# A change to a kernel

A Trainium2 kernel in raw Bass. Each change is traced through the code before it is run; then its result is given, and at the end why.

## The kernel

This version passes the check below. Parts that the changes do not touch are left out, as marked.

~~~python
from contextlib import ExitStack
import concourse.bass as bass
from concourse import mybir
F32 = mybir.dt.float32
F32R = mybir.dt.float32r
ALU = mybir.AluOpType
ACT = mybir.ActivationFunctionType
AX = mybir.AxisListType
def metaformer_kernel(nc, x, w_d, w_u, w_r, w_l, router_w, router_b, expert_w, expert_b, out):
    B, C, H, W = x.shape
    TAPS = w_d.shape[-1]
    E = expert_w.shape[0]
    P = 2 * C
    HP, WP = H // 2, W // 2
    SH = TAPS // 2 + 1
    SHIFTS = [0, -1, 1, -2, 2]
    TAPE = TAPS + 1
    G = 2
    BG = B // G
    REG = B * W
    NV, NH = BG * WP, HP * BG
    CH = 4
    BC = B // CH
    NC = REG // CH
    TN = 128
    TILES = -(-REG // TN)
    TAIL = REG - (TILES - 1) * TN
    NG = TILES * 2
    BIG = 1.0e30
    ctx = ExitStack()
    with ctx:
        def sb(name, shape, dt=F32):
            return ctx.enter_context(nc.sbuf_tensor(name, shape, dt))
        def sem(name):
            return ctx.enter_context(nc.semaphore(name))
# ... lines 36 to 39 left out
        parts = sb("parts", [P, 2 * 2 * REG], F32R)
        nwv = SH * P
        vw = parts[:, 0:4 * nwv].rearrange("p (k l s m) -> p k l s m", k=2, l=2, s=SH)
        NPAD = BG * (WP + 2)
        carry = parts[:, 4 * nwv:4 * nwv + 2 * G * NPAD].rearrange("p (l g b w) -> p l g b w", l=2, g=G, b=BG)
        tok = parts[:, :].rearrange("p (s l n) -> p s l n", s=2, l=2)
        NSM = NG * E
        scratch = sb("scratch", [P, 2 * E * P + 9 * NSM])
# ... lines 48 to 50 left out
        gated = scratch[:, 0:2 * E * P].rearrange("p (a e m) -> p a e m", a=2, e=E)
        sm = scratch[:, 2 * E * P:].rearrange("p (k n e) -> p k n e", k=9, e=E)
        logit, hit, first, rest, second, gate1, gate2 = (sm[:, k] for k in range(7))
        gate = [sm[:, 7], sm[:, 8]]
        late = sb("late", [P, REG])
        hw = late[:, 0:2 * nwv].rearrange("p (k s m) -> p k s m", k=2, s=SH)
        logit_c = late[0:2 * E, :]
        kbuf = sb("kbuf", [P, G, HP, BG])
        sq = sb("sq", [P, 2, NC])
        lnv = sb("lnv", [P, 2, NC])
        rstd = sb("rstd", [P, 2, NC])
        xn = sb("xn", [P, 1, NC])
        ident = sb("ident", [P, P])
        mean_w = sb("mean_w", [P, P])
        center_w = sb("center_w", [P, P])
        eps_c = sb("eps_c", [P, 2])
        rank_w = sb("rank_w", [P, NG, E])
        ew = sb("ew", [P, E * C + E])
        eb = sb("eb", [P, E * C + E])
        em = sb("em", [P, 2, E * C], F32R)
        rm_f = sb("rm_f", [P, P])
        rm = sb("rm", [P, 2, P], F32R)
        best = sb("best", [P, 6, NG])
        banks = [ctx.enter_context(nc.psum_tensor(f"bank{i}", [P, 512], F32)) for i in range(8)]
        CONV = [0, 1]
        CEN, VAR = [2, 3], [4, 5]
        OUTS = [[0, 1], [2, 3]]
        TCEN, AUX = 4, 5
        SUM = [6, 7]
        s_wraw = sem("s_wraw")
        s_eraw = sem("s_eraw")
        s_x = [sem("s_x0"), sem("s_x1")]
# ... lines 83 to 91 left out
        s_em = sem("s_em")
# ... lines 93 to 107 left out
        s_t = sem("s_t")
        s_d2 = sem("s_d2")
        s_sq2 = sem("s_sq2")
        s_v2 = sem("s_v2")
        s_ln2 = sem("s_ln2")
        s_r2 = sem("s_r2")
        s_xn2 = sem("s_xn2")
        s_th = sem("s_th")
        s_tl = sem("s_tl")
        s_lg = sem("s_lg")
        s_lc = sem("s_lc")
        s_lt = sem("s_lt")
        s_sm = sem("s_sm")
        s_ex = sem("s_ex")
        s_p = sem("s_p")
        s_g = sem("s_g")
        s_ps = sem("s_ps")
        s_y = sem("s_y")
        s_o = sem("s_o")
        s_out = sem("s_out")
        block = ctx.enter_context(nc.Block())
        def pair_view(dram, j, q):
            return dram.rearrange("b c (j q) w -> q j c b w", q=2)[q, j]
        @block.sync
        def _(sp):
            def load(j, slot):
                for q in range(2):
                    sp.dma_start(x_in[q * C:(q + 1) * C, slot], pair_view(x, j, q)).then_inc(s_x[slot], 16)
            load(0, 0)
            load(1, 1)
            with sp.Fori(1, HP // 2) as i:
                for slot in range(2):
                    sp.wait_ge(s_d, 2 * CH * i - CH + CH * slot)
                    load(2 * i + slot, slot)
            for slot in range(2):
                sp.wait_ge(s_d, CH * (HP - 1 + slot))
                load(slot, slot)
            def store(j):
                sp.wait_ge(s_o, 2 + TILES * (j + 1))
                for q in range(2):
                    sp.dma_start(pair_view(out, j, q), cols[q * C:(q + 1) * C, j]).then_inc(s_out, 16)
            with sp.Fori(0, HP // 2 - 1) as i:
                for slot in range(2):
                    sp.wait_ge(s_t, CH * (2 * i + slot + 1))
                    load(2 * i + slot + 2, slot)
                    store(2 * i + slot)
            store(HP - 2)
            store(HP - 1)
            sp.wait_ge(s_out, HP * 32)
        @block.gpsimd
        def _(pool):
            nc.gpsimd.memset(ident[:, :], 0.0).then_inc(s_id0, 1)
            pool.wait_ge(s_id0, 1)
            nc.gpsimd.affine_select(out=ident[:, :], in_=ident[:, :], compare_op=ALU.not_equal, fill=1.0,
                                    base=0, pattern=[[-1, P]], channel_multiplier=1).then_inc(s_id, 1)
            def residual(j, slot, c):
                t = cols[:, j, c * BC:(c + 1) * BC]
                nc.gpsimd.tensor_tensor(t, t, x_in[:, slot, c * BC:(c + 1) * BC], ALU.add).then_inc(s_t, 1)
            def pair_sums(n, par):
                pool.wait_ge(s_g, 2 * n + 2 + 4)
                nc.gpsimd.tensor_tensor(gated[:, par, 0:4], gated[:, par, 0:4], gated[:, par, 4:8], ALU.add).then_inc(s_ps, 1)
                pool.wait_ge(s_ps, 2 * n + 1)
                nc.gpsimd.tensor_tensor(gated[:, par, 0:2], gated[:, par, 0:2], gated[:, par, 2:4], ALU.add).then_inc(s_ps, 1)
            def region(j, slot, tiles, tokens, nj, nslot, visit):
                for p in range(TILES):
                    if tokens and p in (0, 1, 3, 5):
                        if p == 0:
                            pool.wait_ge(s_x[nslot], 32 * (HP // 2 + visit))
                        residual(nj, nslot, (p + 1) // 2)
                    if tiles:
                        pair_sums(TILES * j + p, (TILES * slot + p) % 2)
            for g in range(G):
                pool.wait_ge(s_cb[g], 2 * W - 2)
            region(None, None, False, True, 0, 0, 1)
            region(0, 0, True, True, 1, 1, 1)
            with pool.Fori(1, HP // 2) as i:
                region(2 * i - 1, 1, True, True, 2 * i, 0, i + 1)
                region(2 * i, 0, True, True, 2 * i + 1, 1, i + 1)
            region(HP - 1, 1, True, False, None, None, None)
        SMN = 19
        NCST = 4 + E + 2 + 1
        @block.scalar
        def _(act):
# ... lines 191 to 270 left out
            def copy_back(u, w):
                for g in range(G):
                    act.wait_ge(s_k[g], u + 1)
                    act.activation(cols[:, :, g * BG:(g + 1) * BG, w], kbuf[:, g], ACT.Copy).then_inc(s_cb[g], 1)
# ... lines 275 to 279 left out
            def norm_square(j, c):
                act.wait_ge(s_d2, CH * j + c + 1)
                act.activation(sq[:, 0], banks[TCEN][:, 0:NC], ACT.Square).then_inc(s_sq2, 1)
            def norm_std(j, c):
                n = CH * j + c
                act.wait_ge(s_v2, n + 1)
                act.wait_ge(s_xn2, n)
                act.activation(lnv[:, 0], banks[AUX][:, 0:NC], ACT.Ln, bias=eps_c[:, 1:2]).then_inc(s_ln2, 1)
                act.wait_ge(s_ln2, n + 1)
                act.activation(rstd[:, 0], lnv[:, 0], ACT.Exp, scale=-0.5).then_inc(s_r2, 1)
            def round_tokens(j, slot, c):
                act.wait_ge(s_xn2, CH * j + c + 1)
                act.activation(tok[:, slot, 0, c * NC:(c + 1) * NC], xn[:, 0], ACT.Identity,
                               bias=1.0).then_inc(s_th, 1)
            def take_logits(j, c):
                act.wait_ge(s_lg, CH * j + c + 1)
                act.activation(logit_c[:, c * NC:(c + 1) * NC], banks[AUX][0:2 * E, 0:NC], ACT.Copy).then_inc(s_lc, 1)
            def exponential(j):
                act.wait_ge(s_sm, SMN * j + 12)
                act.activation(best[:, 3], best[:, 2], ACT.Exp).then_inc(s_ex, 1)
            def tokens(j, slot, reused):
                for c in range(CH):
                    if c == 0:
                        norm_square(j, 0)
                        norm_std(j, 0)
                        if reused:
                            act.wait_ge(s_p, 2 * TILES * (j - 1))
                    round_tokens(j, slot, c)
                    if c < CH - 1:
                        norm_square(j, c + 1)
                    take_logits(j, c)
                    if c < CH - 1:
                        norm_std(j, c + 1)
                exponential(j)
            tokens(0, 0, False)
            tokens(1, 1, False)
            with act.Fori(1, HP // 2) as i:
                for slot in range(2):
                    tokens(2 * i + slot, slot, True)
        @block.vector
        def _(dve):
            nc.vector.memset(best[:, :, :], 0.0).then_inc(s_xn, 2)
            nc.vector.memset(tape, 0.0).then_inc(s_tape0, 1)
            nc.vector.memset(parts[:, 4 * nwv:4 * nwv + 2 * G * NPAD].bitcast(F32), 0.0).then_inc(s_tape0, 1)
            nc.vector.memset(rm_f[:, :], 0.0).then_inc(s_g, 4)
            nc.vector.memset(lnv[:, 0, 0:1], 0.0).then_inc(s_o, 2)
            nc.vector.memset(lnv[:, 0, 1:2], 0.0).then_inc(s_tra, 1)
            for g in range(G):
                nc.vector.memset(lnv[:, 1, g:g + 1], 0.0).then_inc(s_cb[g], 1)
            for q in range(2):
                for a in range(2):
# ... lines 331 to 363 left out
            dve.wait_ge(s_eraw, 6 * 16)
            nc.vector.tensor_tensor(ew[:, 0:E * C], ew[:, 0:E * C], banks[0][:, 0:E * C], ALU.subtract).then_inc(s_em, 1)
            nc.vector.tensor_tensor(ew[:, E * C:], ew[:, E * C:], banks[1][:, 0:E], ALU.subtract).then_inc(s_em, 1)
            dve.wait_ge(s_em, 2)
            nc.vector.scalar_tensor_tensor(ew[:, :], eb[:, :], 1.0 / C, ew[:, :], ALU.mult, ALU.add).then_inc(s_em, 1)
            dve.wait_ge(s_em, 3)
            dve.wait_ge(s_g, 4)
            nc.vector.tensor_copy(em[:, 0], ew[:, 0:E * C]).then_inc(s_em, 1)
            for q in range(2):
                nc.vector.tensor_copy(rm_f[q * C:(q + 1) * C, q * E:(q + 1) * E], ew[q * C:(q + 1) * C, E * C:]).then_inc(s_em, 1)
            dve.wait_ge(s_em, 6)
            nc.vector.tensor_tensor(em[:, 1], ew[:, 0:E * C], em[:, 0].bitcast(F32), ALU.subtract).then_inc(s_em, 1)
            nc.vector.tensor_copy(rm[:, 0], rm_f[:, :]).then_inc(s_em, 1)
            dve.wait_ge(s_em, 8)
            nc.vector.tensor_tensor(rm[:, 1], rm_f[:, :], rm[:, 0].bitcast(F32), ALU.subtract).then_inc(s_em, 1)
            for g in range(G):
                dve.wait_ge(s_h[g], 1)
                nc.vector.tensor_tensor(carry[:, 1, g, :, 1:WP + 1], rows[:, 0, g * BG:(g + 1) * BG],
                                        carry[:, 0, g, :, 1:WP + 1].bitcast(F32),
                                        ALU.subtract).then_inc(s_l[g], 1)
            def down_step(t, g, between):
                row = rows[:, t, g * BG:(g + 1) * BG]
# ... lines 386 to 425 left out
            PM = 2 * G
# ... lines 427 to 467 left out
            def flat(j):
                return cols[:, j].rearrange("p b w -> p (b w)")
            def normalise(j, c):
                n = CH * j + c
                dve.wait_ge(s_r2, n + 1)
                if c > 0:
                    dve.wait_ge(s_tl, n)
                nc.vector.tensor_tensor(xn[:, 0], banks[TCEN][:, 0:NC], rstd[:, 0], ALU.mult).then_inc(s_xn2, 1)
            def second_part(j, slot, c):
                dve.wait_ge(s_th, CH * j + c + 1)
                nc.vector.scalar_tensor_tensor(tok[:, slot, 1, c * NC:(c + 1) * NC], xn[:, 0], 1.0,
                                               tok[:, slot, 0, c * NC:(c + 1) * NC].bitcast(F32),
                                               ALU.add, ALU.subtract).then_inc(s_tl, 1)
            def spread(v):
                return v.unsqueeze(2).to_broadcast([P, NG, E])
            m1, m2, gap, ex, den, idx = (best[:, k] for k in range(6))
            def softmax_steps(j, slot):
                v = nc.vector
                return [
                    lambda: v.tensor_copy(logit, banks[AUX][:, 0:NSM].rearrange("p (n e) -> p n e", e=E)),
                    lambda: v.tensor_reduce(m1, logit, AX.X, ALU.max),
                    lambda: v.tensor_tensor(hit, logit, spread(m1), ALU.is_equal),
                    lambda: v.tensor_tensor(hit, hit, rank_w[:, :, :], ALU.mult),
                    lambda: v.tensor_reduce(idx, hit, AX.X, ALU.max),
                    lambda: v.tensor_tensor(first, rank_w[:, :, :], spread(idx), ALU.is_equal),
                    lambda: v.scalar_tensor_tensor(rest, first, -BIG, logit, ALU.mult, ALU.add),
                    lambda: v.tensor_reduce(m2, rest, AX.X, ALU.max),
                    lambda: v.tensor_tensor(hit, rest, spread(m2), ALU.is_equal),
                    lambda: v.tensor_tensor(hit, hit, rank_w[:, :, :], ALU.mult),
                    lambda: v.tensor_reduce(idx, hit, AX.X, ALU.max),
                    lambda: v.tensor_tensor(gap, m2, m1, ALU.subtract),
                    lambda: v.tensor_tensor(second, rank_w[:, :, :], spread(idx), ALU.is_equal),
                    lambda: v.tensor_scalar(den, ex, 1.0, None, ALU.add),
                    lambda: v.reciprocal(m1, den),
                    lambda: v.tensor_tensor(gate1, first, spread(m1), ALU.mult),
                    lambda: v.scalar_tensor_tensor(gate2, second, 1.0, spread(ex), ALU.mult, ALU.mult),
                    lambda: v.tensor_tensor(gate2, gate2, spread(m1), ALU.mult),
                    lambda: v.tensor_tensor(gate[slot], gate1, gate2, ALU.add),
                ]
            def softmax(j, slot, lo, hi):
                steps = softmax_steps(j, slot)
                for k in range(lo, hi):
                    if k == 0:
                        dve.wait_ge(s_lt, j + 1)
                    elif k == 13:
                        dve.wait_ge(s_ex, j + 1)
                    if k > 0:
                        dve.wait_ge(s_sm, SMN * j + k)
                    steps[k]().then_inc(s_sm, 1)
            def gate_tile(j, slot, p, before):
                n, par = TILES * j + p, (TILES * slot + p) % 2
                if p == 0:
                    dve.wait_ge(s_sm, SMN * (j + 1))
                if p >= 2 or before:
                    dve.wait_ge(s_y, n - 1)
                for q in range(2):
                    dve.wait_ge(s_p, 2 * n + q + 1)
                    src = banks[OUTS[par][q]][:, 0:E * C].rearrange("p (e c) -> p e c", e=E)
                    scl = gate[slot][:, 2 * p + q].unsqueeze(2).to_broadcast([P, E, C])
                    nc.vector.tensor_tensor(gated[:, par, :, q * C:(q + 1) * C], src, scl, ALU.mult).then_inc(s_g, 1)
            def add_out(j, slot, p):
                n, par = TILES * j + p, (TILES * slot + p) % 2
                width, off = (TN, 0) if p < TILES - 1 else (TAIL, TN - TAIL)
                dst = flat(j)[:, p * TN:p * TN + width]
                dve.wait_ge(s_y, n + 1)
                nc.vector.tensor_tensor(dst, banks[SUM[par]][:, off:off + width], dst, ALU.add).then_inc(s_o, 1)
            def add_behind(j, slot, p, before):
                if p >= 2:
                    add_out(j, slot, p - 2)
                elif before:
                    add_out(j - 1, 1 - slot, TILES + p - 2)
            def region(j, slot, tiles, tokens, nj, nslot, before):
                for p in range(TILES):
                    if tokens and p in (2, 4, 6, 8):
                        normalise(nj, p // 2 - 1)
                    if tiles:
                        gate_tile(j, slot, p, before)
                        add_behind(j, slot, p, before)
                    if tokens:
                        if p in (2, 4, 6, 8):
                            second_part(nj, nslot, p // 2 - 1)
                        if p >= TILES - 3:
                            k = p - (TILES - 3)
                            softmax(nj, nslot, (0, 6, 13)[k], (6, 13, SMN)[k])
            region(None, None, False, True, 0, 0, False)
            region(0, 0, True, True, 1, 1, False)
            with dve.Fori(1, HP // 2) as i:
                region(2 * i - 1, 1, True, True, 2 * i, 0, True)
                region(2 * i, 0, True, True, 2 * i + 1, 1, True)
            region(HP - 1, 1, True, False, None, None, True)
# ... lines 558 to 560 left out
        def _(pe):
# ... lines 562 to 642 left out
            def center_tokens(j, c):
                n = CH * j + c
                pe.wait_ge(s_t, n + 1)
                pe.wait_ge(s_xn2, n)
                mm(banks[TCEN][:, 0:NC], center_w[:, :],
                   cols[:, j, c * BC:(c + 1) * BC].rearrange("p b w -> p (b w)"),
                   start=True, stop=True).then_inc(s_d2, 1)
            def variance_tokens(j, c, first):
                n = CH * j + c
                pe.wait_ge(s_sq2, n + 1)
                if c > 0:
                    pe.wait_ge(s_lc, n)
                elif not first:
                    pe.wait_ge(s_sm, SMN * (j - 1) + 1)
                mm(banks[AUX][:, 0:NC], mean_w[:, :], sq[:, 0], start=True, stop=True).then_inc(s_v2, 1)
            def logits(j, slot, c):
                n = CH * j + c
                pe.wait_ge(s_tl, n + 1)
                span = slice(c * NC, (c + 1) * NC)
                mm(banks[AUX][:, 0:NC], rm[:, 0], tok[:, slot, 0, span], start=True, stop=False)
                mm(banks[AUX][:, 0:NC], rm[:, 1], tok[:, slot, 0, span], start=False, stop=False)
                mm(banks[AUX][:, 0:NC], rm[:, 0], tok[:, slot, 1, span], start=False, stop=True).then_inc(s_lg, 1)
            def tile_lo(p):
                return min(p * TN, REG - TN)
            def turn_logits(j):
                pe.wait_ge(s_lc, CH * (j + 1))
                for p in range(TILES):
                    last = mm(banks[AUX][:, 2 * E * p:2 * E * (p + 1)], logit_c[:, tile_lo(p):tile_lo(p) + TN],
                              ident[0:2 * E, 0:2 * E], start=True, stop=True)
                last.then_inc(s_lt, 1)
            def experts(j, slot, p):
                n, par = TILES * j + p, (TILES * slot + p) % 2
                span = slice(tile_lo(p), tile_lo(p) + TN)
                pe.wait_ge(s_g, 2 * n + 2)
                for a, b in ((0, 0), (0, 1), (1, 0)):
                    for q in range(2):
                        half = slice(q * C, (q + 1) * C)
                        last = mm(banks[OUTS[par][q]][:, 0:E * C], tok[half, slot, a, span], em[half, b],
                                  start=(a, b) == (0, 0), stop=(a, b) == (1, 0))
                        if (a, b) == (1, 0):
                            last.then_inc(s_p, 1)
            def sum_experts(n, par):
                pe.wait_ge(s_ps, 2 * n + 2)
                pe.wait_ge(s_o, n + 1)
                for e in range(2):
                    last = mm(banks[SUM[par]][:, 0:TN], gated[:, par, e], ident[:, :],
                              start=e == 0, stop=e == 1, is_transpose=True)
                last.then_inc(s_y, 1)
            def region(j, slot, tiles, tokens, nj, nslot, before, first):
                for p in range(TILES):
                    if tokens and p in (3, 5, 7, 9):
                        logits(nj, nslot, p // 2 - 1)
                    if tiles:
                        experts(j, slot, p)
                        if p >= 2 or before:
                            sum_experts(TILES * j + p - 2, (TILES * slot + p) % 2)
                    if tokens:
                        if p in (0, 2, 4, 6):
                            center_tokens(nj, p // 2)
                        if p in (1, 3, 5, 7):
                            variance_tokens(nj, p // 2, first)
                        if p == 10:
                            turn_logits(nj)
            pe.wait_ge(s_em, 9)
            region(None, None, False, True, 0, 0, False, True)
            region(0, 0, True, True, 1, 1, False, False)
            with pe.Fori(1, HP // 2) as i:
                region(2 * i - 1, 1, True, True, 2 * i, 0, True, False)
                region(2 * i, 0, True, True, 2 * i + 1, 1, True, False)
            region(HP - 1, 1, True, False, None, None, True, False)
            sum_experts(TILES * HP - 2, 0)
            sum_experts(TILES * HP - 1, 1)
_INS = ['x', 'L0_conv_w_d', 'L0_conv_w_u', 'L0_conv_w_r', 'L0_conv_w_l',
        'L0_ffn_router_w', 'L0_ffn_router_b', 'L0_ffn_expert_w', 'L0_ffn_expert_b']
def kernel(**inputs):
    import numpy as np
    import concourse.bacc as bacc
    from concourse.bass_utils import run_bass_kernel_spmd
    nc = bacc.Bacc("TRN2", target_bir_lowering=False, num_devices=1)
    arrays, args = {}, []
    for name in _INS:
        a = np.ascontiguousarray(inputs[name])
        arrays[name] = a
        args.append(nc.dram_tensor(name, a.shape, mybir.dt.from_np(a.dtype), kind="ExternalInput").ap())
    shape = arrays['x'].shape
    args.append(nc.dram_tensor("result", shape, F32, kind="ExternalOutput").ap())
    metaformer_kernel(nc, *args)
    r = run_bass_kernel_spmd(nc, [arrays], core_ids=[0])
    return r.results[0]["result"]
~~~

## The check

Each version is built for the chip and then run in the instruction-level simulator with its race detector on. The run must end, and the outputs must be finite and agree with the reference within bounds. A version can fail by a data race, a semaphore race, a deadlock, NaN or inf, wrong values, a read of memory that it has not written, or a refusal by the build. The simulator fills memory that was never written with NaN and refuses most reads of bytes that still belong to an earlier tile. The race detector takes semaphore waits and drains, with what follows from them, as order. Queue order serves between TensorE's matmuls and transposes, except in the row-tile case below; on another engine it does not order a compute instruction's write after an earlier compute instruction's read, whatever the distance. It also counts as data races, when nothing orders them, two engines on one PSUM bank and 32-partition quadrant, reads included; two matmuls from different row tiles of one tiling mode into one bank and quadrant; and two Pool instructions in which different Q7 cores both read or both write the same 16 partitions, the cores being counted from each operand's start partition. A wait on an engine's compute instruction covers its earlier compute instructions. Most reads of SBUF or PSUM bytes last written under another tensor's name are refused, padding included.

## Change 1, to the kernel above

~~~diff
--- before.py
+++ after.py
@@ -42,19 +42,19 @@
         vw = parts[:, 0:4 * nwv].rearrange("p (k l s m) -> p k l s m", k=2, l=2, s=SH)
         NPAD = BG * (WP + 2)
         carry = parts[:, 4 * nwv:4 * nwv + 2 * G * NPAD].rearrange("p (l g b w) -> p l g b w", l=2, g=G, b=BG)
-        tok = parts[:, :].rearrange("p (s l n) -> p s l n", s=2, l=2)
+        tok = parts[:, :].rearrange("p (s q n) -> p s q n", s=2, q=2)
         NSM = NG * E
         scratch = sb("scratch", [P, 2 * E * P + 9 * NSM])
         raw_w = scratch[:, 0:4 * C * TAPS].rearrange("p (k n) -> p k n", k=4)
         tape = act_buf[:, (HP * REG - 4 * C * TAPE):].rearrange("p (k t c) -> p k t c", k=4, t=TAPE)
         new_row = scratch[:, 0:2 * 2 * G * NV].rearrange("p (a q g n) -> p a q g n", a=2, q=2, g=G)
-        gated = scratch[:, 0:2 * E * P].rearrange("p (a e m) -> p a e m", a=2, e=E)
         sm = scratch[:, 2 * E * P:].rearrange("p (k n e) -> p k n e", k=9, e=E)
         logit, hit, first, rest, second, gate1, gate2 = (sm[:, k] for k in range(7))
         gate = [sm[:, 7], sm[:, 8]]
-        late = sb("late", [P, REG])
+        late = sb("late", [P, SH * 2 * P])
         hw = late[:, 0:2 * nwv].rearrange("p (k s m) -> p k s m", k=2, s=SH)
-        logit_c = late[0:2 * E, :]
+        gated = [scratch[:, 0:E * P], scratch[:, E * P:2 * E * P], late[:, 0:E * P]]
+        gated = [g.rearrange("p (e m) -> p e m", e=E) for g in gated]
         kbuf = sb("kbuf", [P, G, HP, BG])
         sq = sb("sq", [P, 2, NC])
         lnv = sb("lnv", [P, 2, NC])
@@ -68,15 +68,27 @@
         ew = sb("ew", [P, E * C + E])
         eb = sb("eb", [P, E * C + E])
         em = sb("em", [P, 2, E * C], F32R)
-        rm_f = sb("rm_f", [P, P])
-        rm = sb("rm", [P, 2, P], F32R)
+        rm = sb("rm", [P, 2, E], F32R)
         best = sb("best", [P, 6, NG])
         banks = [ctx.enter_context(nc.psum_tensor(f"bank{i}", [P, 512], F32)) for i in range(8)]
         CONV = [0, 1]
         CEN, VAR = [2, 3], [4, 5]
         OUTS = [[0, 1], [2, 3]]
-        TCEN, AUX = 4, 5
-        SUM = [6, 7]
+        TLN = [4, 7]
+        LOG = 5
+        SUM = [banks[6][:, 0:TN], banks[6][:, 256:256 + TN]]
+        ACT_TILES = (0, 2, 4, 6, 7, 8, 9, 11)
+        SEQ = 2 * TILES
+        def gates(engine, j, p, q):
+            mine = [(a, b) for a in range(TILES) for b in range(2) if (a in ACT_TILES and b == 1) == (engine == "act")]
+            return len(mine) * j + sum(m <= (p, q) for m in mine)
+        def stage(slot, p):
+            return gated[(TILES * slot + p) % 3]
+        def stage_age(slot, p):
+            k = TILES * slot + p
+            return next(d for d in range(1, SEQ) if (k - d) % SEQ % 3 == k % 3)
+        def later(n):
+            return not isinstance(n, int) or n > 0
         s_wraw = sem("s_wraw")
         s_eraw = sem("s_eraw")
         s_x = [sem("s_x0"), sem("s_x1")]
@@ -114,13 +126,12 @@
         s_xn2 = sem("s_xn2")
         s_th = sem("s_th")
         s_tl = sem("s_tl")
-        s_lg = sem("s_lg")
-        s_lc = sem("s_lc")
         s_lt = sem("s_lt")
         s_sm = sem("s_sm")
         s_ex = sem("s_ex")
         s_p = sem("s_p")
         s_g = sem("s_g")
+        s_ga = sem("s_ga")
         s_ps = sem("s_ps")
         s_y = sem("s_y")
         s_o = sem("s_o")
@@ -146,13 +157,17 @@
                 sp.wait_ge(s_o, 2 + TILES * (j + 1))
                 for q in range(2):
                     sp.dma_start(pair_view(out, j, q), cols[q * C:(q + 1) * C, j]).then_inc(s_out, 16)
-            with sp.Fori(0, HP // 2 - 1) as i:
+            def reload(j, slot):
+                sp.wait_ge(s_t, CH * (j - 1))
+                load(j, slot)
+            reload(2, 0)
+            with sp.Fori(0, HP // 2 - 2) as i:
                 for slot in range(2):
-                    sp.wait_ge(s_t, CH * (2 * i + slot + 1))
-                    load(2 * i + slot + 2, slot)
+                    reload(2 * i + slot + 3, 1 - slot)
                     store(2 * i + slot)
-            store(HP - 2)
-            store(HP - 1)
+            reload(HP - 1, 1)
+            for j in range(HP - 4, HP):
+                store(j)
             sp.wait_ge(s_out, HP * 32)
         @block.gpsimd
         def _(pool):
@@ -163,28 +178,36 @@
             def residual(j, slot, c):
                 t = cols[:, j, c * BC:(c + 1) * BC]
                 nc.gpsimd.tensor_tensor(t, t, x_in[:, slot, c * BC:(c + 1) * BC], ALU.add).then_inc(s_t, 1)
-            def pair_sums(n, par):
-                pool.wait_ge(s_g, 2 * n + 2 + 4)
-                nc.gpsimd.tensor_tensor(gated[:, par, 0:4], gated[:, par, 0:4], gated[:, par, 4:8], ALU.add).then_inc(s_ps, 1)
-                pool.wait_ge(s_ps, 2 * n + 1)
-                nc.gpsimd.tensor_tensor(gated[:, par, 0:2], gated[:, par, 0:2], gated[:, par, 2:4], ALU.add).then_inc(s_ps, 1)
-            def region(j, slot, tiles, tokens, nj, nslot, visit):
+            def pair_sums(j, slot, p):
+                pool.wait_ge(s_g, gates("dve", j, p, 1))
+                if p in ACT_TILES:
+                    pool.wait_ge(s_ga, gates("act", j, p, 1))
+                buf = stage(slot, p)
+                nc.gpsimd.tensor_tensor(buf[:, 0:4], buf[:, 0:4], buf[:, 4:8], ALU.add).then_inc(s_ps, 1)
+            def region(j, slot, ahead, visit):
                 for p in range(TILES):
-                    if tokens and p in (0, 1, 3, 5):
-                        if p == 0:
-                            pool.wait_ge(s_x[nslot], 32 * (HP // 2 + visit))
-                        residual(nj, nslot, (p + 1) // 2)
-                    if tiles:
-                        pair_sums(TILES * j + p, (TILES * slot + p) % 2)
+                    if ahead is not None and p in (6, 8, 10, 12):
+                        if p == 6:
+                            pool.wait_ge(s_x[slot], 32 * (HP // 2 + visit))
+                        residual(ahead, slot, p // 2 - 3)
+                    if j is not None:
+                        pair_sums(j, slot, p)
             for g in range(G):
                 pool.wait_ge(s_cb[g], 2 * W - 2)
-            region(None, None, False, True, 0, 0, 1)
-            region(0, 0, True, True, 1, 1, 1)
-            with pool.Fori(1, HP // 2) as i:
-                region(2 * i - 1, 1, True, True, 2 * i, 0, i + 1)
-                region(2 * i, 0, True, True, 2 * i + 1, 1, i + 1)
-            region(HP - 1, 1, True, False, None, None, None)
+            region(None, 0, 0, 1)
+            region(None, 1, 1, 1)
+            region(0, 0, 2, 2)
+            with pool.Fori(1, HP // 2 - 1) as i:
+                region(2 * i - 1, 1, 2 * i + 1, i + 1)
+                region(2 * i, 0, 2 * i + 2, i + 2)
+            region(HP - 3, 1, HP - 1, HP // 2)
+            region(HP - 2, 0, None, None)
+            region(HP - 1, 1, None, None)
         SMN = 19
+        GAP_STEP = 12
+        STEP_AT = [(7, 1), (7, 2), (8, 0), (8, 1), (8, 2), (9, 0), (9, 1), (9, 2), (10, 0), (10, 1), (10, 2),
+                   (10, 2), (11, 0), (11, 1), (11, 1), (11, 2), (11, 2), (12, 0), (12, 1)]
+        EXP_TILE = STEP_AT[GAP_STEP - 1][0] + 1
         NCST = 4 + E + 2 + 1
         @block.scalar
         def _(act):
@@ -279,49 +302,69 @@
                 copy_back(u, w)
             def norm_square(j, c):
                 act.wait_ge(s_d2, CH * j + c + 1)
-                act.activation(sq[:, 0], banks[TCEN][:, 0:NC], ACT.Square).then_inc(s_sq2, 1)
+                act.activation(sq[:, c % 2], banks[TLN[c % 2]][:, 0:NC], ACT.Square).then_inc(s_sq2, 1)
             def norm_std(j, c):
                 n = CH * j + c
                 act.wait_ge(s_v2, n + 1)
-                act.wait_ge(s_xn2, n)
-                act.activation(lnv[:, 0], banks[AUX][:, 0:NC], ACT.Ln, bias=eps_c[:, 1:2]).then_inc(s_ln2, 1)
+                act.activation(lnv[:, c % 2], banks[TLN[1 - c % 2]][:, 0:NC], ACT.Ln, bias=eps_c[:, 1:2]).then_inc(s_ln2, 1)
                 act.wait_ge(s_ln2, n + 1)
-                act.activation(rstd[:, 0], lnv[:, 0], ACT.Exp, scale=-0.5).then_inc(s_r2, 1)
-            def round_tokens(j, slot, c):
+                act.activation(rstd[:, c % 2], lnv[:, c % 2], ACT.Exp, scale=-0.5).then_inc(s_r2, 1)
+            def first_part(j, slot, c):
                 act.wait_ge(s_xn2, CH * j + c + 1)
-                act.activation(tok[:, slot, 0, c * NC:(c + 1) * NC], xn[:, 0], ACT.Identity,
-                               bias=1.0).then_inc(s_th, 1)
-            def take_logits(j, c):
-                act.wait_ge(s_lg, CH * j + c + 1)
-                act.activation(logit_c[:, c * NC:(c + 1) * NC], banks[AUX][0:2 * E, 0:NC], ACT.Copy).then_inc(s_lc, 1)
+                if c == 0 and later(j - 1):
+                    act.wait_ge(s_p, 2 * TILES * (j - 1))
+                for q in range(2):
+                    half = slice(q * C, (q + 1) * C)
+                    act.activation(tok[half, slot, q, c * NC:(c + 1) * NC], xn[half, 0], ACT.Identity,
+                                   bias=1.0).then_inc(s_th, 1)
             def exponential(j):
-                act.wait_ge(s_sm, SMN * j + 12)
+                act.wait_ge(s_sm, SMN * j + GAP_STEP)
                 act.activation(best[:, 3], best[:, 2], ACT.Exp).then_inc(s_ex, 1)
-            def tokens(j, slot, reused):
-                for c in range(CH):
-                    if c == 0:
-                        norm_square(j, 0)
-                        norm_std(j, 0)
-                        if reused:
-                            act.wait_ge(s_p, 2 * TILES * (j - 1))
-                    round_tokens(j, slot, c)
-                    if c < CH - 1:
-                        norm_square(j, c + 1)
-                    take_logits(j, c)
-                    if c < CH - 1:
-                        norm_std(j, c + 1)
-                exponential(j)
-            tokens(0, 0, False)
-            tokens(1, 1, False)
-            with act.Fori(1, HP // 2) as i:
-                for slot in range(2):
-                    tokens(2 * i + slot, slot, True)
+            def gate_odd(j, slot, p):
+                n = TILES * j + p
+                act.wait_ge(s_sm, SMN * (j + 1))
+                if later(n - stage_age(slot, p) + 1):
+                    act.wait_ge(s_y, n - stage_age(slot, p) + 1)
+                act.wait_ge(s_p, 2 * n + 2)
+                for e in range(E):
+                    last = act.activation(stage(slot, p)[:, e, C:P], banks[OUTS[(TILES * slot + p) % 2][1]][:, e * C:(e + 1) * C],
+                                          ACT.Copy, scale=gate[slot][:, 2 * p + 1, e:e + 1])
+                last.then_inc(s_ga, 1)
+            def region(j, slot, now, ahead):
+                for p in range(TILES):
+                    if now is not None:
+                        if p in (1, 3, 5):
+                            first_part(now, 1 - slot, (p + 1) // 2)
+                        if p in (1, 3):
+                            norm_square(now, (p + 3) // 2)
+                        if p in (0, 2, 4):
+                            norm_std(now, p // 2 + 1)
+                        if p == EXP_TILE:
+                            exponential(now)
+                    if ahead is not None:
+                        if p == 10:
+                            norm_square(ahead, 0)
+                        if p == 11:
+                            norm_std(ahead, 0)
+                        if p == 12:
+                            first_part(ahead, slot, 0)
+                            norm_square(ahead, 1)
+                    if j is not None and p in ACT_TILES:
+                        gate_odd(j, slot, p)
+            region(None, 0, None, 0)
+            region(None, 1, 0, 1)
+            region(0, 0, 1, 2)
+            with act.Fori(1, HP // 2 - 1) as i:
+                region(2 * i - 1, 1, 2 * i, 2 * i + 1)
+                region(2 * i, 0, 2 * i + 1, 2 * i + 2)
+            region(HP - 3, 1, HP - 2, HP - 1)
+            region(HP - 2, 0, HP - 1, None)
+            region(HP - 1, 1, None, None)
         @block.vector
         def _(dve):
             nc.vector.memset(best[:, :, :], 0.0).then_inc(s_xn, 2)
             nc.vector.memset(tape, 0.0).then_inc(s_tape0, 1)
             nc.vector.memset(parts[:, 4 * nwv:4 * nwv + 2 * G * NPAD].bitcast(F32), 0.0).then_inc(s_tape0, 1)
-            nc.vector.memset(rm_f[:, :], 0.0).then_inc(s_g, 4)
             nc.vector.memset(lnv[:, 0, 0:1], 0.0).then_inc(s_o, 2)
             nc.vector.memset(lnv[:, 0, 1:2], 0.0).then_inc(s_tra, 1)
             for g in range(G):
@@ -367,15 +410,11 @@
             dve.wait_ge(s_em, 2)
             nc.vector.scalar_tensor_tensor(ew[:, :], eb[:, :], 1.0 / C, ew[:, :], ALU.mult, ALU.add).then_inc(s_em, 1)
             dve.wait_ge(s_em, 3)
-            dve.wait_ge(s_g, 4)
             nc.vector.tensor_copy(em[:, 0], ew[:, 0:E * C]).then_inc(s_em, 1)
-            for q in range(2):
-                nc.vector.tensor_copy(rm_f[q * C:(q + 1) * C, q * E:(q + 1) * E], ew[q * C:(q + 1) * C, E * C:]).then_inc(s_em, 1)
-            dve.wait_ge(s_em, 6)
+            nc.vector.tensor_copy(rm[:, 0], ew[:, E * C:]).then_inc(s_em, 1)
+            dve.wait_ge(s_em, 5)
             nc.vector.tensor_tensor(em[:, 1], ew[:, 0:E * C], em[:, 0].bitcast(F32), ALU.subtract).then_inc(s_em, 1)
-            nc.vector.tensor_copy(rm[:, 0], rm_f[:, :]).then_inc(s_em, 1)
-            dve.wait_ge(s_em, 8)
-            nc.vector.tensor_tensor(rm[:, 1], rm_f[:, :], rm[:, 0].bitcast(F32), ALU.subtract).then_inc(s_em, 1)
+            nc.vector.tensor_tensor(rm[:, 1], ew[:, E * C:], rm[:, 0].bitcast(F32), ALU.subtract).then_inc(s_em, 1)
             for g in range(G):
                 dve.wait_ge(s_h[g], 1)
                 nc.vector.tensor_tensor(carry[:, 1, g, :, 1:WP + 1], rows[:, 0, g * BG:(g + 1) * BG],
@@ -470,21 +509,24 @@
             def normalise(j, c):
                 n = CH * j + c
                 dve.wait_ge(s_r2, n + 1)
-                if c > 0:
-                    dve.wait_ge(s_tl, n)
-                nc.vector.tensor_tensor(xn[:, 0], banks[TCEN][:, 0:NC], rstd[:, 0], ALU.mult).then_inc(s_xn2, 1)
+                if later(n):
+                    dve.wait_ge(s_tl, 2 * n)
+                nc.vector.tensor_tensor(xn[:, 0], banks[TLN[c % 2]][:, 0:NC], rstd[:, c % 2], ALU.mult).then_inc(s_xn2, 1)
             def second_part(j, slot, c):
-                dve.wait_ge(s_th, CH * j + c + 1)
-                nc.vector.scalar_tensor_tensor(tok[:, slot, 1, c * NC:(c + 1) * NC], xn[:, 0], 1.0,
-                                               tok[:, slot, 0, c * NC:(c + 1) * NC].bitcast(F32),
-                                               ALU.add, ALU.subtract).then_inc(s_tl, 1)
+                dve.wait_ge(s_th, 2 * (CH * j + c + 1))
+                span = slice(c * NC, (c + 1) * NC)
+                for q in range(2):
+                    half, other = slice(q * C, (q + 1) * C), slice((1 - q) * C, (2 - q) * C)
+                    nc.vector.scalar_tensor_tensor(tok[other, slot, q, span], xn[half, 0], 1.0,
+                                                   tok[half, slot, q, span].bitcast(F32),
+                                                   ALU.add, ALU.subtract).then_inc(s_tl, 1)
             def spread(v):
                 return v.unsqueeze(2).to_broadcast([P, NG, E])
             m1, m2, gap, ex, den, idx = (best[:, k] for k in range(6))
             def softmax_steps(j, slot):
                 v = nc.vector
                 return [
-                    lambda: v.tensor_copy(logit, banks[AUX][:, 0:NSM].rearrange("p (n e) -> p n e", e=E)),
+                    lambda: v.tensor_reduce(logit, banks[LOG][:, 0:2 * NSM].rearrange("p (n l e) -> p n e l", l=2, e=E), AX.X, ALU.add),
                     lambda: v.tensor_reduce(m1, logit, AX.X, ALU.max),
                     lambda: v.tensor_tensor(hit, logit, spread(m1), ALU.is_equal),
                     lambda: v.tensor_tensor(hit, hit, rank_w[:, :, :], ALU.mult),
@@ -499,62 +541,71 @@
                     lambda: v.tensor_tensor(second, rank_w[:, :, :], spread(idx), ALU.is_equal),
                     lambda: v.tensor_scalar(den, ex, 1.0, None, ALU.add),
                     lambda: v.reciprocal(m1, den),
+                    lambda: v.tensor_tensor(m2, ex, m1, ALU.mult),
                     lambda: v.tensor_tensor(gate1, first, spread(m1), ALU.mult),
-                    lambda: v.scalar_tensor_tensor(gate2, second, 1.0, spread(ex), ALU.mult, ALU.mult),
-                    lambda: v.tensor_tensor(gate2, gate2, spread(m1), ALU.mult),
+                    lambda: v.tensor_tensor(gate2, second, spread(m2), ALU.mult),
                     lambda: v.tensor_tensor(gate[slot], gate1, gate2, ALU.add),
                 ]
-            def softmax(j, slot, lo, hi):
+            def softmax(j, slot, at):
                 steps = softmax_steps(j, slot)
-                for k in range(lo, hi):
-                    if k == 0:
-                        dve.wait_ge(s_lt, j + 1)
-                    elif k == 13:
-                        dve.wait_ge(s_ex, j + 1)
-                    if k > 0:
-                        dve.wait_ge(s_sm, SMN * j + k)
-                    steps[k]().then_inc(s_sm, 1)
-            def gate_tile(j, slot, p, before):
-                n, par = TILES * j + p, (TILES * slot + p) % 2
-                if p == 0:
-                    dve.wait_ge(s_sm, SMN * (j + 1))
-                if p >= 2 or before:
-                    dve.wait_ge(s_y, n - 1)
-                for q in range(2):
-                    dve.wait_ge(s_p, 2 * n + q + 1)
-                    src = banks[OUTS[par][q]][:, 0:E * C].rearrange("p (e c) -> p e c", e=E)
-                    scl = gate[slot][:, 2 * p + q].unsqueeze(2).to_broadcast([P, E, C])
-                    nc.vector.tensor_tensor(gated[:, par, :, q * C:(q + 1) * C], src, scl, ALU.mult).then_inc(s_g, 1)
+                for k in range(SMN):
+                    if STEP_AT[k] == at:
+                        if k == 0:
+                            dve.wait_ge(s_lt, j + 1)
+                        elif k == GAP_STEP + 1:
+                            dve.wait_ge(s_ex, j + 1)
+                        if k > 0:
+                            dve.wait_ge(s_sm, SMN * j + k)
+                        steps[k]().then_inc(s_sm, 1)
+            def gate_half(j, slot, p, q):
+                n = TILES * j + p
+                if q == 0:
+                    if p == 0:
+                        dve.wait_ge(s_sm, SMN * (j + 1))
+                    if later(n - stage_age(slot, p) + 1):
+                        dve.wait_ge(s_y, n - stage_age(slot, p) + 1)
+                dve.wait_ge(s_p, 2 * n + q + 1)
+                src = banks[OUTS[(TILES * slot + p) % 2][q]][:, 0:E * C].rearrange("p (e c) -> p e c", e=E)
+                scl = gate[slot][:, 2 * p + q].unsqueeze(2).to_broadcast([P, E, C])
+                nc.vector.tensor_tensor(stage(slot, p)[:, :, q * C:(q + 1) * C], src, scl, ALU.mult).then_inc(s_g, 1)
             def add_out(j, slot, p):
                 n, par = TILES * j + p, (TILES * slot + p) % 2
                 width, off = (TN, 0) if p < TILES - 1 else (TAIL, TN - TAIL)
                 dst = flat(j)[:, p * TN:p * TN + width]
                 dve.wait_ge(s_y, n + 1)
-                nc.vector.tensor_tensor(dst, banks[SUM[par]][:, off:off + width], dst, ALU.add).then_inc(s_o, 1)
-            def add_behind(j, slot, p, before):
+                nc.vector.tensor_tensor(dst, SUM[par][:, off:off + width], dst, ALU.add).then_inc(s_o, 1)
+            def add_behind(j, slot, p):
                 if p >= 2:
                     add_out(j, slot, p - 2)
-                elif before:
+                elif later(j):
                     add_out(j - 1, 1 - slot, TILES + p - 2)
-            def region(j, slot, tiles, tokens, nj, nslot, before):
+            def region(j, slot, now, ahead):
                 for p in range(TILES):
-                    if tokens and p in (2, 4, 6, 8):
-                        normalise(nj, p // 2 - 1)
-                    if tiles:
-                        gate_tile(j, slot, p, before)
-                        add_behind(j, slot, p, before)
-                    if tokens:
-                        if p in (2, 4, 6, 8):
-                            second_part(nj, nslot, p // 2 - 1)
-                        if p >= TILES - 3:
-                            k = p - (TILES - 3)
-                            softmax(nj, nslot, (0, 6, 13)[k], (6, 13, SMN)[k])
-            region(None, None, False, True, 0, 0, False)
-            region(0, 0, True, True, 1, 1, False)
-            with dve.Fori(1, HP // 2) as i:
-                region(2 * i - 1, 1, True, True, 2 * i, 0, True)
-                region(2 * i, 0, True, True, 2 * i + 1, 1, True)
-            region(HP - 1, 1, True, False, None, None, True)
+                    if now is not None and p in (1, 3, 5):
+                        normalise(now, (p + 1) // 2)
+                    if ahead is not None and p == TILES - 1:
+                        normalise(ahead, 0)
+                    for part in range(3):
+                        if j is not None:
+                            if part == 2:
+                                add_behind(j, slot, p)
+                            elif part == 0 or p not in ACT_TILES:
+                                gate_half(j, slot, p, part)
+                        if now is not None:
+                            softmax(now, 1 - slot, (p, part))
+                    if now is not None and p in (1, 3, 5):
+                        second_part(now, 1 - slot, (p + 1) // 2)
+                    if ahead is not None and p == TILES - 1:
+                        second_part(ahead, slot, 0)
+            region(None, 0, None, 0)
+            region(None, 1, 0, 1)
+            region(0, 0, 1, 2)
+            with dve.Fori(1, HP // 2 - 1) as i:
+                region(2 * i - 1, 1, 2 * i, 2 * i + 1)
+                region(2 * i, 0, 2 * i + 1, 2 * i + 2)
+            region(HP - 3, 1, HP - 2, HP - 1)
+            region(HP - 2, 0, HP - 1, None)
+            region(HP - 1, 1, None, None)
             add_out(HP - 1, 1, TILES - 2)
             add_out(HP - 1, 1, TILES - 1)
         @block.tensor
@@ -643,75 +694,88 @@
             def center_tokens(j, c):
                 n = CH * j + c
                 pe.wait_ge(s_t, n + 1)
-                pe.wait_ge(s_xn2, n)
-                mm(banks[TCEN][:, 0:NC], center_w[:, :],
+                if later(n):
+                    pe.wait_ge(s_ln2, n)
+                mm(banks[TLN[c % 2]][:, 0:NC], center_w[:, :],
                    cols[:, j, c * BC:(c + 1) * BC].rearrange("p b w -> p (b w)"),
                    start=True, stop=True).then_inc(s_d2, 1)
-            def variance_tokens(j, c, first):
+            def variance_tokens(j, c):
                 n = CH * j + c
                 pe.wait_ge(s_sq2, n + 1)
-                if c > 0:
-                    pe.wait_ge(s_lc, n)
-                elif not first:
-                    pe.wait_ge(s_sm, SMN * (j - 1) + 1)
-                mm(banks[AUX][:, 0:NC], mean_w[:, :], sq[:, 0], start=True, stop=True).then_inc(s_v2, 1)
-            def logits(j, slot, c):
-                n = CH * j + c
-                pe.wait_ge(s_tl, n + 1)
-                span = slice(c * NC, (c + 1) * NC)
-                mm(banks[AUX][:, 0:NC], rm[:, 0], tok[:, slot, 0, span], start=True, stop=False)
-                mm(banks[AUX][:, 0:NC], rm[:, 1], tok[:, slot, 0, span], start=False, stop=False)
-                mm(banks[AUX][:, 0:NC], rm[:, 0], tok[:, slot, 1, span], start=False, stop=True).then_inc(s_lg, 1)
+                if later(n):
+                    pe.wait_ge(s_xn2, n)
+                mm(banks[TLN[1 - c % 2]][:, 0:NC], mean_w[:, :], sq[:, c % 2], start=True, stop=True).then_inc(s_v2, 1)
             def tile_lo(p):
                 return min(p * TN, REG - TN)
-            def turn_logits(j):
-                pe.wait_ge(s_lc, CH * (j + 1))
+            def logits(j, slot, c):
+                pe.wait_ge(s_tl, 2 * (CH * j + c + 1))
+                if c == 0 and later(j):
+                    pe.wait_ge(s_sm, SMN * (j - 1) + 1)
                 for p in range(TILES):
-                    last = mm(banks[AUX][:, 2 * E * p:2 * E * (p + 1)], logit_c[:, tile_lo(p):tile_lo(p) + TN],
-                              ident[0:2 * E, 0:2 * E], start=True, stop=True)
-                last.then_inc(s_lt, 1)
+                    if c * NC < tile_lo(p) + TN <= (c + 1) * NC:
+                        for q in range(2):
+                            k = 2 * E * (2 * p + q)
+                            last = mm(banks[LOG][:, k:k + 2 * E], tok[:, slot, q, tile_lo(p):tile_lo(p) + TN],
+                                      rm[:, :, :].rearrange("p l e -> p (l e)"), start=True, stop=True)
+                if c == CH - 1:
+                    last.then_inc(s_lt, 1)
             def experts(j, slot, p):
-                n, par = TILES * j + p, (TILES * slot + p) % 2
-                span = slice(tile_lo(p), tile_lo(p) + TN)
-                pe.wait_ge(s_g, 2 * n + 2)
-                for a, b in ((0, 0), (0, 1), (1, 0)):
-                    for q in range(2):
-                        half = slice(q * C, (q + 1) * C)
-                        last = mm(banks[OUTS[par][q]][:, 0:E * C], tok[half, slot, a, span], em[half, b],
-                                  start=(a, b) == (0, 0), stop=(a, b) == (1, 0))
-                        if (a, b) == (1, 0):
-                            last.then_inc(s_p, 1)
-            def sum_experts(n, par):
-                pe.wait_ge(s_ps, 2 * n + 2)
+                n, span = TILES * j + p, slice(tile_lo(p), tile_lo(p) + TN)
+                for q in range(2):
+                    sem_g, engine = (s_ga, "act") if q == 1 and (p - 2) % TILES in ACT_TILES else (s_g, "dve")
+                    if p >= 2:
+                        pe.wait_ge(sem_g, gates(engine, j, p - 2, q))
+                    elif later(j):
+                        pe.wait_ge(sem_g, gates(engine, j - 1, p - 2 + TILES, q))
+                    for b in range(2):
+                        last = mm(banks[OUTS[(TILES * slot + p) % 2][q]][:, 0:E * C], tok[:, slot, q, span], em[:, b],
+                                  start=b == 0, stop=b == 1)
+                    last.then_inc(s_p, 1)
+            def sum_experts(j, slot, p):
+                n = TILES * j + p
+                pe.wait_ge(s_ps, n + 1)
                 pe.wait_ge(s_o, n + 1)
-                for e in range(2):
-                    last = mm(banks[SUM[par]][:, 0:TN], gated[:, par, e], ident[:, :],
-                              start=e == 0, stop=e == 1, is_transpose=True)
+                for e in range(E // 2):
+                    last = mm(SUM[(TILES * slot + p) % 2], stage(slot, p)[:, e], ident[:, :],
+                              start=e == 0, stop=e == E // 2 - 1, is_transpose=True)
                 last.then_inc(s_y, 1)
-            def region(j, slot, tiles, tokens, nj, nslot, before, first):
+            def region(j, slot, now, ahead):
                 for p in range(TILES):
-                    if tokens and p in (3, 5, 7, 9):
-                        logits(nj, nslot, p // 2 - 1)
-                    if tiles:
+                    if now is not None and p == 7:
+                        logits(now, 1 - slot, CH - 1)
+                    if j is not None:
                         experts(j, slot, p)
-                        if p >= 2 or before:
-                            sum_experts(TILES * j + p - 2, (TILES * slot + p) % 2)
-                    if tokens:
-                        if p in (0, 2, 4, 6):
-                            center_tokens(nj, p // 2)
-                        if p in (1, 3, 5, 7):
-                            variance_tokens(nj, p // 2, first)
+                    if now is not None:
+                        if p in (1, 3, 5):
+                            logits(now, 1 - slot, p // 2)
+                        if p in (0, 2, 4):
+                            variance_tokens(now, p // 2 + 1)
+                        if p in (1, 3):
+                            center_tokens(now, (p + 3) // 2)
+                    if ahead is not None:
                         if p == 10:
-                            turn_logits(nj)
-            pe.wait_ge(s_em, 9)
-            region(None, None, False, True, 0, 0, False, True)
-            region(0, 0, True, True, 1, 1, False, False)
-            with pe.Fori(1, HP // 2) as i:
-                region(2 * i - 1, 1, True, True, 2 * i, 0, True, False)
-                region(2 * i, 0, True, True, 2 * i + 1, 1, True, False)
-            region(HP - 1, 1, True, False, None, None, True, False)
-            sum_experts(TILES * HP - 2, 0)
-            sum_experts(TILES * HP - 1, 1)
+                            center_tokens(ahead, 0)
+                        if p == 11:
+                            variance_tokens(ahead, 0)
+                        if p == 12:
+                            center_tokens(ahead, 1)
+                    if j is not None:
+                        if p >= 2:
+                            sum_experts(j, slot, p - 2)
+                        elif later(j):
+                            sum_experts(j - 1, 1 - slot, TILES + p - 2)
+            pe.wait_ge(s_em, 7)
+            region(None, 0, None, 0)
+            region(None, 1, 0, 1)
+            region(0, 0, 1, 2)
+            with pe.Fori(1, HP // 2 - 1) as i:
+                region(2 * i - 1, 1, 2 * i, 2 * i + 1)
+                region(2 * i, 0, 2 * i + 1, 2 * i + 2)
+            region(HP - 3, 1, HP - 2, HP - 1)
+            region(HP - 2, 0, HP - 1, None)
+            region(HP - 1, 1, None, None)
+            sum_experts(HP - 1, 1, TILES - 2)
+            sum_experts(HP - 1, 1, TILES - 1)
 _INS = ['x', 'L0_conv_w_d', 'L0_conv_w_u', 'L0_conv_w_r', 'L0_conv_w_l',
         'L0_ffn_router_w', 'L0_ffn_router_b', 'L0_ffn_expert_w', 'L0_ffn_expert_b']
 def kernel(**inputs):
~~~

### Trace

1. Hunks in order.
- Names: `tok` becomes (slot, q, n). `late` goes from REG to `SH*2*P`. `gated` becomes three buffers, two in `scratch` and one in `late`. `logit_c` and `rm_f` go, and `rm` is [P,2,E].
- Banks: `TLN=[4,7]`, `LOG=5`, and `SUM` becomes two column ranges of bank 6.
- Helpers `gates`, `stage`, `stage_age`, `later`. Semaphores `s_lg`, `s_lc` go; `s_ga` is new.
- SP: `reload` runs three rows ahead of `store`.
- Pool: residual two regions ahead, one add per tile in `pair_sums`.
- ACT: norms pipelined, `first_part` by halves, `gate_odd` on eight tiles.
- DVE: `rm` setup, `normalise` on alternating banks, `second_part` by halves, softmax spread by `STEP_AT`, `gate_half`, `add_out` on the new `SUM`.
- PE: variance and centre share banks 4 and 7, logits taken with tokens stationary, experts with K=128, four transposes per tile.

2. Shapes. `gated[..4:8]` gives E=8, and `p` up to 12 in `STEP_AT` gives TILES=13, so NG=26 and NSM=208. P=128 gives C=64. Does `late[:, 0:E*P]` (1024 columns) fit `SH*2*P`? `SHIFTS` has five entries, which suggests TAPS=9, SH=5 and 1280 columns. The input shapes are not printed, so this rests on SHIFTS. `late` then shrinks if REG is the 1537 or more that 13 tiles need. LOG uses columns up to 16*25+16=416 of 512. No growth worth a space sum.

3. SP and Pool counts. `reload(j)` waits `s_t >= 4*(j-1)`: residuals through row j-2 have read the slot. Row 2i+slot+3 has parity 1-slot, as passed. Pool waits `32*(HP//2+visit)`; row 2 has visit 2, row 2i+1 visit i+1, the last row HP//2. These match the loads. The SP loop stores through HP-5 and the tail stores HP-4 to HP-1.

4. Stage ring. `(13*slot+p)%3` over period 26: k=24→0, 25→1, then 0→0, 1→1, 2→2. `stage_age` gives 2, 2 and 5 at the wrap, otherwise 3. The writers wait `s_y >= n-age+1`, the transposes of the last user. With age 2 the writer needs `sum_experts` of n-2, which PE issues after `experts(n)`; that needs gates n-2, so no cycle. Pool's earlier read and write precede that `s_y` through `s_ps`.

5. Gate counts. DVE makes 18 per region, ACT 8. `experts(n)` waits for gates n-2 on each q, on `s_ga` exactly when q is 1 and the tile is in `ACT_TILES`. `pair_sums` waits both. The removed `s_g` start of 4 went with its memset and wait, so counting from zero agrees. Does `gate[slot]` get overwritten while ACT reads it as scale? Its last ACT read is tile 11 of region j-1; `experts(j,0)` waits that `s_ga` before its q=1 matmuls, and DVE waits the next tile's `s_p` long before step 18.

6. Norm banks. `center(n)` writes TLN[c%2], which held variance n-1, after `s_ln2 >= n`. `variance(n)` writes the other bank after `s_xn2 >= n`, the read by `normalise(n-1)`. Ln(n) reads that bank, with DVE on the opposite one. `sq`, `lnv` and `rstd` alternate; writing entry n follows `s_d2` or `s_v2`, which stand behind the use at n-2. `xn` is rewritten after `s_tl >= 2*n`. All ordered.

7. Deadlock. In region j at p=12, ACT's `first_part` of row j+2 waits `s_p >= 26*(j+1)`, all experts of region j. `experts` 12 needs gates of tile 10, which DVE makes, and no ACT gate is pending behind (11 is done, 12 not in the tuple). `exponential` is at p=11, while DVE step 11 is at (10,2) and step 13 at (11,1): satisfied. Logits c=3 at p=7 needs `second_part` at p=5, and step 0 at (7,1) follows. No cycle found.

8. Values. `tok[:,slot,q]` has high parts in half q, low parts in the other; `em` and `rm` carry the weights for both halves if `ew` is replicated, as the former half-by-half matmuls used it. Contracting 128 rows over b=0,1 gives all four products. LOG columns hold (n, l, e) and step 0 adds over l. Softmax has 19 steps; `m2 = ex*m1` comes after its last use as the second maximum. Chunk windows cover every tile, and tile 12 falls in c=3. LOG is rewritten after `s_sm >= 19*(j-1)+1`. Fine.

9. Bank 6. `SUM = [banks[6][:, 0:TN], banks[6][:, 256:256 + TN]]` puts both parities in one bank, all quadrants. PE `sum_experts(n)` waits `s_ps >= n+1` and `s_o >= n+1`. `s_o` starts at 2 from the memset and `add_out(m)` brings it to m+3, so the wait covers only `add_out(n-2)`. DVE's `add_out(n-1)` waits `s_y >= n`, after `sum_experts(n-1)`. Is anything between `add_out(n-1)` reading bank 6 and `sum_experts(n)` writing it?

10. Middle trip n=7 in a region. DVE at p=8: `gate_half(8,0)`, then `add_out(6)`. PE at p=9: `experts(9)` waits gates of tile 7, then `sum_experts(7)` waits `pair_sums(7)`, which also waits gates 7, and `s_o >= 8`, which is `add_out(5)`. DVE's order is gates 7, `add_out(5)`, gate 8, `add_out(6)`. Every PE wait is met before `add_out(6)` is issued, and no token work on PE falls at p=9. In the other direction, `add_out(6)` waits `s_y >= 7`, set by `sum_experts(6)`, not 7. So neither orders the other. With separate banks 6 and 7 the same two-tile slack was enough; with one bank it is not.

11. Earliest trip, n=1 in region 0: `sum_experts(1)` waits `s_o >= 2`, met by the memset alone. At PE p=3, `logits(1,·,1)` needs `second_part` at DVE p=1, while `add_out(0)` is at DVE p=2. Unordered already there. The Trainium skill names the hazard: TensorE writing a bank and quadrant while VectorE reads it is a collision even at disjoint columns.

12. Remaining places. `gate_odd` on ACT and `gate_half` on DVE read different OUTS banks (q=1 and q=0). `ACT.Copy` with a [P,1] scale and half-partition operands start at 0 or 64, which are legal starts. The SBUF inputs of `second_part` start in the same quadrant. The bodies in the left-out lines are not guessed at.

13. Weighing: sizes, counts, values and liveness close. The pair `add_out(n-1)` and `sum_experts(n)` on bank 6 is unordered from tile 1 onward, in every region, and the check counts that as a data race. Forecast: a data race on PSUM bank 6.

Verdict before the run: it fails with a data race (chance of passing: 10 in 100).

### Result

The version failed with a data race.

~~~text
PsumBankConflict: PSUM bank conflict (core 0): PE WRITE(bank6) and the earlier DVE READ(bank6) both use PSUM bank 6, partitions 0-31, and nothing orders them: the earlier instruction is DVE instruction #1121 and engine PE is only synchronized with DVE instructions through #1119.
Prior Instruction I-2908 : DVE TensorTensor wait:S[s_y]>=1 out=[dt.float32@act_buf_set:[[28800, 128], [1, 128]]] in=[dt.float32@bank6_set:[[512, 128], [1, 128]], dt.float32@act_buf_set:[[28800, 128], [1, 128]]] op=AluOpType.add  update:S[s_o]++1
Current Instruction I-4737 :  PE Matmult wait:S[s_o]>=2 out=[dt.float32@bank6_set+256:[[512, 128], [1, 128]]] in=[dt.float32@ident_set:[[128, 128], [1, 128]], dt.float32@scratch_set+1024:[[3920, 128], [1, 128]]] start_tensor_calc=True stop_tensor_calc=False is_transpose=True tile_size=(128, 128) tile_position=(0, 0) 
~~~

## Trying a fix

Steps 9 and 11 found this fault. The message's DVE read is `add_out(0)` (`s_y>=1`); the PE write at `bank6+256` is `sum_experts(1)` with `s_o>=2`, satisfied by the memset. The one-bank `SUM` needs `add_out(n-1)` finished, hence `s_o >= n + 2`.

~~~diff
--- before.py
+++ after.py
@@ -735,5 +735,5 @@
                 n = TILES * j + p
                 pe.wait_ge(s_ps, n + 1)
-                pe.wait_ge(s_o, n + 1)
+                pe.wait_ge(s_o, n + 2)
                 for e in range(E // 2):
                     last = mm(SUM[(TILES * slot + p) % 2], stage(slot, p)[:, e], ident[:, :],
~~~

With the memset's 2, count n+2 includes `add_out(n-1)`, so each write into bank 6 follows the last read there; `s_y` already orders the opposite pair. Tile 0 still starts at 2. The new risk is deadlock: DVE issues `add_out(n-1)` after gates n+1 and needs only `sum_experts(n-1)`, earlier on PE. The final wait also closes. A hidden second fault, perhaps resting on left-out lines, is the remaining doubt. Chance of passing: 86 in 100.

The patched version passed the check.

The run confirms the one-line wait and its liveness in the simulator; the patched version was not run on a chip. It cures the fault: the added order is just what one bank needs. It gives up `sum_experts(n)` overlapping `add_out(n-1)` and keeps the packed `SUM`. In the forecast, "needs only `sum_experts(n-1)`" fits its `s_y` wait alone: the gates before it also wait for `experts(n+1)`, earlier on PE. No other printed line uses bank 6.

## Why change 1 failed

The deciding rule is the check's: two engines on one PSUM bank and 32-partition quadrant need an order between them, even at disjoint columns. Before the change the same `s_o` wait sufficed because `SUM = [6, 7]` gave neighbouring tiles different banks. A chip would meet the fault whenever the two accesses overlap in time: the Trainium skill's PSUM page reports a collision error and wrong read data for this pairing, disjoint columns included.

The trace in hindsight. Steps 9 and 11 decided it, and both hold. Step 10's middle trip has the same gap, but the first run did not reach it, since the checker stopped at tile 1; the same wait orders it in the patched version.

Step 2 infers TAPS from SHIFTS. The message's scratch width of 3920 equals 2048+1872, confirming E=8 and NG=26. Step 8 assumes `ew` is replicated over both halves, which left-out lines set. Step 12 splits the `OUTS` banks too simply: on the five tiles outside `ACT_TILES`, `gate_half` reads the q=1 banks as well, and what keeps it apart from `gate_odd` there is that `experts` waits for the gates two tiles back and the gates wait for `experts`. The failing run did not settle the liveness and value claims in steps 7 and 8; the patched version ended with outputs within bounds, which bears them out in the simulator.

To carry over. When a change packs two alternating PSUM outputs into disjoint columns of one bank, recount whether each writer's wait covers the other output's latest read; a wait two tiles back, with no other order, suffices only while the outputs lie in separate banks or separate 32-partition quadrants.
